# A change to a kernel

A Trainium2 kernel in raw Bass for eight cores. Each change is traced through the code before it is run; then its result is given, and at the end why.

## The inputs

From the reference program:

~~~python
kernel_name = 'mk_adaln_d1_jaxref_1024_3e96fd'
def setup_inputs(seed: int = 0):
    np.random.seed(seed)
    _w = jnp.asarray
    def _L0_attn_setup():
        import jax, jax.numpy as jnp
        import numpy as np
        B, N, DIM = (2, 2048, 1024)
        H = 16
        HD = DIM // H
        key = jax.random.key(seed)
        ks = jax.random.split(key, 4)
        x = jax.random.normal(ks[0], (B, N, DIM), dtype=jnp.float32)
        w_qkv = jax.random.normal(ks[1], (DIM, 3 * DIM), dtype=jnp.float32) / np.sqrt(DIM)
        w_proj = jax.random.normal(ks[2], (DIM, DIM), dtype=jnp.float32) / np.sqrt(DIM)
        b_proj = jax.random.normal(ks[3], (DIM,), dtype=jnp.float32) * 0.01
        return {'x': x, 'w_qkv': w_qkv, 'w_proj': w_proj, 'b_proj': b_proj}
    _L0_attn_in = _L0_attn_setup()
    def _L0_ffn_setup():
        import jax, jax.numpy as jnp
        import numpy as np
        BLOCK = 16
        _GRID = jnp.array([0.0, 0.5, 1.0, 1.5, 2.0, 3.0, 4.0, 6.0], dtype=jnp.float32)
        _MID = jnp.array([0.25, 0.75, 1.25, 1.75, 2.5, 3.5, 5.0], dtype=jnp.float32)
        def fp4_quant_dequant(x):
            shape = x.shape
            xb = x.reshape(shape[:-1] + (shape[-1] // BLOCK, BLOCK))
            scale = jnp.max(jnp.abs(xb), axis=-1, keepdims=True) / 6.0
            scale = jnp.maximum(scale, jnp.float32(1e-12))
            xn = xb / scale
            idx = jnp.searchsorted(_MID, jnp.abs(xn))
            q = _GRID[idx] * jnp.sign(xn) * scale
            return q.reshape(shape)
        def fp4_linear(x, w):
            xq = fp4_quant_dequant(x)
            wq = fp4_quant_dequant(w)
            return jnp.einsum('bsk,nk->bsn', xq, wq)
        key = jax.random.key(seed)
        k1, k2, k3, k4 = jax.random.split(key, 4)
        H, I = (1024, 2816)
        x = jax.random.normal(k1, (4, 4096, H), dtype=jnp.float32)
        w_gate = jax.random.normal(k2, (I, H), dtype=jnp.float32) * 0.02
        w_up = jax.random.normal(k3, (I, H), dtype=jnp.float32) * 0.02
        w_down = jax.random.normal(k4, (H, I), dtype=jnp.float32) * 0.02
        return {'x': x, 'w_gate': w_gate, 'w_up': w_up, 'w_down': w_down}
    _L0_ffn_in = _L0_ffn_setup()
    _L0_c = _w((lambda *s: np.random.randn(*s).astype(np.float32) * 0.05)(4, 1024))
    _L0_wmod = _w((lambda *s: np.random.randn(*s).astype(np.float32) * 0.05)(1024, 6 * 1024) * (1024 ** -0.5))
    _d = {
        "L0_attn_x": _L0_attn_in["x"],
        "L0_attn_w_qkv": _L0_attn_in["w_qkv"],
        "L0_attn_w_proj": _L0_attn_in["w_proj"],
        "L0_attn_b_proj": _L0_attn_in["b_proj"],
        "L0_ffn_w_gate": _L0_ffn_in["w_gate"],
        "L0_ffn_w_up": _L0_ffn_in["w_up"],
        "L0_ffn_w_down": _L0_ffn_in["w_down"],
        "L0_c": _L0_c,
        "L0_wmod": _L0_wmod,
    }
    _x0 = _d["L0_attn_x"]
    _d["L0_attn_x"] = jax.random.normal(jax.random.fold_in(jax.random.key(seed), 1), (4, 4096, 1024), dtype=_x0.dtype)
    del _x0
    return _d
~~~

## The kernel

This version passes the check below. Parts that the changes do not touch are left out, as marked.

~~~python
import contextlib
import numpy as np
import concourse.bass as bass
import concourse.mybir as mybir
from concourse.bass_utils import run_bass_kernel_spmd
F32 = mybir.dt.float32
BF16 = mybir.dt.bfloat16
I32 = mybir.dt.int32
ALU = mybir.AluOpType
AF = mybir.ActivationFunctionType
AX = mybir.AxisListType.X
P = 128
N, D, NH, FI = 4096, 1024, 16, 2816
SL = 512
T = N // 2
KC = D // P
NSL = N // SL
KT = N // P
FIC = FI // P
QS = 512
NQS = T // QS
TH = T // 2
NPP = NH // 2
NB = NPP * NQS
QN = 2048
NMP = 16
HG = [(0, 8), (8, 8), (16, 4), (20, 2)]
def build():
    nc = bass.Bass("TRN2", target_bir_lowering=False)
    x_in = nc.dram_tensor("x", [D, N], F32, kind="ExternalInput").ap()
    wqkv_in = nc.dram_tensor("wqkv", [D, 3 * D], F32, kind="ExternalInput").ap()
    wproj_in = nc.dram_tensor("wproj", [D, D], F32, kind="ExternalInput").ap()
    bproj_in = nc.dram_tensor("bproj", [P, KC], F32, kind="ExternalInput").ap()
    cvec_in = nc.dram_tensor("cvec", [P, D], F32, kind="ExternalInput").ap()
    wmod_in = nc.dram_tensor("wmod", [P, 6 * KC, D], F32, kind="ExternalInput").ap()
    wgate_in = nc.dram_tensor("wgate", [P, KC, FI], F32, kind="ExternalInput").ap()
    wup_in = nc.dram_tensor("wup", [P, KC, FI], F32, kind="ExternalInput").ap()
    wdown_in = nc.dram_tensor("wdown", [P, FIC, D], F32, kind="ExternalInput").ap()
    ident_in = nc.dram_tensor("ident", [P, P], F32, kind="ExternalInput").ap()
    ind_in = nc.dram_tensor("ind", [4, P], F32, kind="ExternalInput").ap()
    out_dram = nc.dram_tensor("out", [D, T], F32, kind="ExternalOutput").ap()
    vscr = nc.dram_tensor("vscr", [NPP, P, KT, 130], BF16, kind="Internal").ap()
    sscr = nc.dram_tensor("sscr", [2, 1024], F32, kind="Internal").ap()
    rscr = nc.dram_tensor("rscr", [2, 2, 1024], BF16, kind="Internal").ap()
    wq_dr = nc.dram_tensor("wq_dr", [33, P, QN], BF16, kind="Internal").ap()
# ... lines 46 to 48 left out
    vscr_k = vscr.rearrange("a p k m -> k p a m")
    es = contextlib.ExitStack()
    def sb(name, shape, dt, stack=None):
        return (stack or es).enter_context(nc.sbuf_tensor(name, shape, dt))
    def psum(name, parts, free, stack):
        banks = -(-free * 4 // 2048)
        return stack.enter_context(nc.psum_tensor(name, [parts, banks * 512], F32))
    def sem(name):
        return es.enter_context(nc.semaphore(name))
    def sems(name, n):
        return [sem(f"{name}{i}") for i in range(n)]
# ... lines 60 to 64 left out
    modc = sb("modc", [P, 6 * KC], F32)
# ... lines 66 to 85 left out
        wm = sb("wm", [P, 2 * KC, D], F32, mA)
# ... lines 87 to 100 left out
    with contextlib.ExitStack() as m1:
        wv_sb = sb("wv", [P, KC, D], BF16, m1)
        xb1 = sb("xbf", [P, KC, SL], BF16, m1)
        rstd1 = sb("rstdf", [P, SL], F32, m1)
        nmr1 = sb("nmrf", [P, SL], F32, m1)
        csil = sb("csil", [P, D], F32, m1)
        xs = [sb(f"xs{i}", [P, KC, SL], F32, m1) for i in range(3)]
        xsq1 = sb("xsqf", [P, KC, SL], BF16, m1)
        vst = [sb(f"vst{i}", [P, NH * 65], BF16, m1) for i in range(2)]
        scr1 = sb("scr1", [P, 2, D], F32, m1)
        mean1 = [psum(f"mean1_{i}", P, SL, m1) for i in range(2)]
        ex21 = [psum(f"ex21_{i}", P, SL, m1) for i in range(2)]
        v_ps = [psum(f"v_ps{i}", P, 512, m1) for i in range(2)]
        aux = [psum(f"aux{i}", P, 512, m1) for i in range(2)]
    with contextlib.ExitStack() as m3:
        O = sb("O", [P, KC, T], BF16, m3)
        vb = [sb(f"vb{i}", [P, KT, 130], BF16, m3) for i in range(2)]
        pbuf = [sb(f"pb{i}", [P, 1024], BF16, m3) for i in range(4)]
        wtile = [sb(f"wtile{i}", [P, QN], F32, m3) for i in range(2)]
        wqp = sb("wqp", [P, QN], F32, m3)
        wqr = sb("wqr", [P, QN], BF16, m3)
        wqs = [sb(f"wqs{i}", [P, 512], F32, m3) for i in range(2)]
        wout = [sb(f"wout{i}", [P, QN], BF16, m3) for i in range(2)]
        sst = [sb(f"sst{i}", [P, 1024], F32, m3) for i in range(2)]
        s_ps = [psum(f"s_ps{i}", P, 1024, m3) for i in range(2)]
        pv_ps = psum("pv_ps", 65, 1024, m3)
# ... lines 127 to 147 left out
    WP = ([(src[:, :, 256 * j:256 * (j + 1)], 8, 256, wq_dr[2 * j + u])
# ... lines 149 to 152 left out
             for m in range(2)])
    NWP = len(WP)
    WD0 = [22, 26, 30, 32]
    YB = [(2, 3, 2, 4) if b % 4 < 3 else (1, 2, 1, 7) for b in range(NB)]
    PIECE_BLOCK = [min((2 * NMP + 1 + 9 * (i + 1) - 1) // 11, NB - 1) for i in range(NWP)]
    s_bar = sem("s_bar")
    d_cc, d_bp, d_id, d_ind = sem("d_cc"), sem("d_bp"), sem("d_id"), sem("d_ind")
    d_wm = sems("d_wm", 4)
    d_x = sems("d_x", 3)
    d_wv = sem("d_wv")
    d_wqk = sems("d_wqk", 2)
    s_silu, s_mod, s_cast, s_xsq, s_stat, s_m2a, s_vara, s_rsa, s_ya, s_h = (
        sem(n) for n in ("s_silu", "s_mod", "s_cast", "s_xsq", "s_stat", "s_m2a", "s_vara", "s_rsa", "s_ya", "s_h"))
    s_one, s_v, s_vd, s_va_ = sem("s_one"), sem("s_v"), sem("s_vd"), sem("s_va_")
    d_vs = sems("d_vs", 2)
    s_prj, s_pev, s_sq, s_nrm, s_nmx = (sem(n) for n in ("s_prj", "s_pev", "s_sq", "s_nrm", "s_nmx"))
    s_kq, s_ktr, s_kp, s_kb, s_negc = (sem(n) for n in ("s_kq", "s_ktr", "s_kp", "s_kb", "s_negc"))
    d_v = sems("d_v", 2)
    s_S, s_E, s_PV, s_oev = (sem(n) for n in ("s_S", "s_E", "s_PV", "s_oev"))
    d_s1, d_s2, d_s3, d_s4 = sems("d_s1_", 2), sems("d_s2_", 2), sems("d_s3_", 2), sems("d_s4_", 2)
    s_rec, s_bc, s_on = sem("s_rec"), sem("s_bc"), sem("s_on")
# ... lines 174 to 177 left out
        sem(n) for n in ("s_xb", "s_st", "s_m2", "s_va", "s_rs2", "s_y", "s_h2", "s_h2q"))
# ... lines 179 to 181 left out
    def barrier(e, k):
        e.drain().then_inc(s_bar, 1)
        e.wait_ge(s_bar, 5 * k)
    def act_table(e, set_id):
        e.add_instruction(mybir.InstLoadActFuncSet(
            name=nc.get_next_instruction_name(), act_func_set_id=set_id, ins=[], outs=[]))
    TI = [(w, s) for s in range(4) for w in (1, 0)] + [(1, s) for s in range(4, NSL)]
    T0 = [2 * s if s < 4 else 4 + s for s in range(NSL)] + [12]
    NU = 2 * FIC
    HP = [(c0, n, m) for c0, n in HG for m in range(n // 2)]
    HP0 = [0, 4, 8, 10, 11]
    def prog_sync(e):
        e.dma_start(csil[:], cvec_in[:]).then_inc(d_cc, 16)
        e.dma_start(xs[0][:], xr[:, :, 0:SL]).then_inc(d_x[0], 16)
        for i in range(2):
            e.dma_start(wm[:, 4 * i:4 * (i + 1), :], wmod_in[:, 4 * i:4 * (i + 1), :]).then_inc(d_wm[i], 16)
        e.dma_start(ident[:], ident_in[:]).then_inc(d_id, 16)
        e.dma_start(bpcol[:], bproj_in[:]).then_inc(d_bp, 16)
        for s in range(1, 3):
            e.dma_start(xs[s][:], xr[:, :, SL * s:SL * (s + 1)]).then_inc(d_x[s], 16)
        def store_v(kt):
            e.wait_ge(s_vd, kt + 1)
            e.wait_ge(s_va_, kt + 1)
            e.dma_start(vscr_k[kt], vst[kt % 2][:].rearrange("p (a m) -> p a m", a=NPP)).then_inc(d_vs[kt % 2], 16)
        for s in range(NSL):
            if s + 3 < NSL:
                e.wait_ge(s_h, s + 1)
                e.dma_start(xs[s % 3][:], xr[:, :, SL * (s + 3):SL * (s + 4)]).then_inc(d_x[s % 3], 16)
            for kt in range(4 * s, 4 * s + 4):
                store_v(kt)
        for i in range(2):
            e.wait_ge(d_vs[i], 16 * (KT // 2))
        barrier(e, 1)
        def load_v(pp):
            e.dma_start(vb[pp % 2][:], vscr[pp]).then_inc(d_v[pp % 2], 16)
        def gather_sums(k):
            b = k % 2
            e.wait_ge(s_oev, k + 1)
            e.dma_start(sscr[b:b + 1, :], sst[b][64:65, :]).then_inc(d_s1[b], 16)
            e.wait_ge(d_s1[b], 16 * (k // 2 + 1))
            e.dma_start(rsum[b][:], sscr[b].rearrange("(p j) -> p j", j=8)).then_inc(d_s2[b], 16)
        def spread_rec(k):
            b = k % 2
            e.wait_ge(s_rec, k + 1)
            e.dma_start(rscr[b].rearrange("t (p j) -> p t j", j=8), rhl[b][:]).then_inc(d_s3[b], 16)
            e.wait_ge(d_s3[b], 16 * (k // 2 + 1))
            e.dma_start(rrow[b][:], rscr[b].rearrange("t (h n) -> (t h) n", h=2)).then_inc(d_s4[b], 16)
# ... lines 229 to 252 left out
        def load_gu(n):
            th, j = divmod(n, 11)
            if n >= 2:
                e.wait_ge(s_gu, NU * ((n - 2) // 11) + 4 * ((n - 2) % 11) + 4)
            e.dma_start(wgu[n % 2][:], wq_dr[2 * j:2 * j + 2].rearrange("u p n -> p u n")).then_inc(d_wg[n % 2], 16)
# ... lines 258 to 281 left out
    def prog_gpsimd(e):
        e.dma_start(ind4[:], ind_in[:]).then_inc(d_ind, 16)
        def load_wqk(pp):
            if pp >= 2:
                e.wait_ge(s_prj, 12 * (pp - 1))
            for u in range(2):
                e.dma_start(wqk[pp % 2][:, :, P * u:P * (u + 1)],
                            wqkv_r[:, :, D * u + P * pp:D * u + P * (pp + 1)]).then_inc(d_wqk[pp % 2], 16)
        for i in range(4):
            e.wait_ge(d_wm[i], 16)
        e.dma_start(wv_sb[:], wqkv_r[:, :, 2 * D:3 * D]).then_inc(d_wv, 16)
        load_wqk(0)
        load_wqk(1)
        barrier(e, 1)
        def load_piece(i):
            if i >= 2:
                e.wait_ge(s_pq, i - 1)
            if i < NMP:
                e.dma_start(wtile[i % 2][:].rearrange("p (r k) -> p r k", r=2),
                            wmod_in[:, 2 * KC + 2 * i:2 * KC + 2 * i + 2, :]).then_inc(d_pw[i % 2], 16)
            else:
                src, n, w, _ = WP[i - NMP]
                e.dma_start(wtile[i % 2][:, 0:n * w].rearrange("p (c n) -> p c n", c=n),
                            src).then_inc(d_pw[i % 2], 16)
        nxt = 0
        for pp in range(NPP):
            if pp + 2 < NPP:
                load_wqk(pp + 2)
            if pp == NPP - 1:
                e.wait_ge(s_S, KT * NQS * (NPP - 1))
                for kc in range(KC):
                    e.dma_start(wpj[kc], wproj_in[P * kc:P * (kc + 1), :]).then_inc(d_wpj, 16)
# ... lines 314 to 317 left out
        barrier(e, 3)
    def prog_scalar(e):
        act_table(e, 18)
        for i in range(2, 4):
            e.dma_start(wm[:, 4 * i:4 * (i + 1), :], wmod_in[:, 4 * i:4 * (i + 1), :]).then_inc(d_wm[i], 16)
        e.wait_ge(d_cc, 16)
        e.activation(csil[:], csil[:], AF.Silu).then_inc(s_silu, 1)
        act_table(e, 6)
        def squares(s):
            e.wait_ge(d_x[s % 3], 16 * (s // 3 + 1))
            if s >= 1:
                e.wait_ge(s_stat, s)
            e.activation(xsq1[:], xs[s % 3][:], AF.Square).then_inc(s_xsq, 1)
        def rstd_first(s):
            e.wait_ge(s_stat, s + 1)
            if s >= 1:
                e.wait_ge(s_ya, 4 * s)
            e.activation(rstd1[:], mean1[s % 2][:], AF.Square).then_inc(s_m2a, 1)
            e.wait_ge(s_vara, s + 1)
            e.activation(rstd1[:], rstd1[:], AF.Ln, bias=eps5[:], scale=1.0)
            e.drain()
            e.activation(rstd1[:], rstd1[:], AF.Exp, scale=-0.5).then_inc(s_rsa, 1)
        def affine(s, g):
            e.wait_ge(s_ya, 4 * s + g + 1)
            for c in (2 * g, 2 * g + 1):
                i = e.activation(h[:, c, SL * s:SL * (s + 1)], xs[s % 3][:, c, :], AF.Identity,
                                 bias=sa[:, c:c + 1], scale=ca1[:, c:c + 1])
            if g == 3:
                i.then_inc(s_h, 1)
        def evict_v(kt):
            e.wait_ge(s_v, 2 * kt + 2)
            if kt >= 2:
                e.wait_ge(d_vs[kt % 2], 16 * (kt // 2))
            e.copy(vst[kt % 2][:].rearrange("p (h m) -> p h m", m=65)[:, 8:16, 0:64],
                   v_ps[1][:].rearrange("p (h m) -> p h m", m=64)).then_inc(s_va_, 1)
        def bound(pp):
            e.wait_ge(s_kb, pp + 1)
            e.activation(nsq[:], aux[1][:, 256:257], AF.Ln, bias=eps30[:], scale=1.0)
            e.drain()
            e.activation(nsq[:], nsq[:], AF.Exp, scale=0.5)
            e.drain()
            e.activation(negc[pp % 2][:], nsq[:], AF.Identity, scale=-0.125).then_inc(s_negc, 1)
        squares(0)
        rstd_first(0)
        e.wait_ge(s_mod, 1)
        for g in range(4):
            affine(0, g)
        squares(1)
        e.wait_ge(s_one, 1)
        for s in range(NSL):
            nxt = s + 1 < NSL
# ... lines 369 to 384 left out
        for b in range(NB):
            pp, qs = divmod(b, NQS)
            for kt in range(KT):
                G = KT * b + kt
                e.wait_ge(s_S, G + 1)
                if G >= 4:
                    e.wait_ge(s_PV, G - 3)
                e.activation(pbuf[G % 4][:], s_ps[G % 2][:], AF.Exp,
                             bias=negc[pp % 2][:], scale=0.125).then_inc(s_E, 1)
                if qs == NQS - 1 and kt == 29 and pp + 1 < NPP:
                    bound(pp + 1)
        barrier(e, 2)
        def moments(jj):
            qs, oc = divmod(jj, KC)
            xs = x_own[:, oc, QS * qs:QS * (qs + 1)]
            e.wait_ge(s_pjev, jj + 1)
            if jj >= 2:
                e.wait_ge(s_st, jj - 1)
            e.copy(xb[jj % 2][:], xs)
            e.activation(xsq[jj % 2][:], xs, AF.Square).then_inc(s_xb, 1)
        def rstd_of(qs):
            b = qs % 2
            e.wait_ge(s_st, KC * (qs + 1))
            if qs >= 2:
                e.wait_ge(s_y, 2 * (qs - 1))
            e.activation(rstd[b][:], mean_ps[b][:], AF.Square).then_inc(s_m2, 1)
            e.wait_ge(s_va, qs + 1)
            e.activation(rstd[b][:], rstd[b][:], AF.Ln, bias=eps5[:], scale=1.0)
            e.drain()
            e.activation(rstd[b][:], rstd[b][:], AF.Exp, scale=-0.5).then_inc(s_rs2, 1)
        def modulate(k):
            y = (qt, qp)[k % 2][:].rearrange("p (c n) -> p c n", c=KC)
            e.wait_ge(s_y, k + 1)
            for c in range(KC):
                i = e.activation(h2q[:, c, 256 * k:256 * (k + 1)], y[:, c, :], AF.Identity,
                                 bias=sbm[:, c:c + 1], scale=cb1[:, c:c + 1])
            i.then_inc(s_h2, 1)
# ... lines 422 to 440 left out
    def prog_vector(e):
        def quant(x_ap, out_ap, n, w, t, p, r, s6, rc):
            t3, p3, r3 = (v.rearrange("p (c n) -> p c n", c=n) for v in (t, p, r))
            m, sh = s6[:, 0:w], rc[:, 0:w]
            e.tensor_reduce(m, x_ap.rearrange("p c n -> p n c"), AX, ALU.max, apply_absolute_value=True)
            e.drain()
            yield
            step = 1
            while step < 16 // n:
                e.stream_shuffle(sh, m, [q ^ step for q in range(32)])
                e.drain()
                e.tensor_tensor(m, m, sh, ALU.max)
                e.drain()
                step *= 2
            e.tensor_scalar(m, m, 1.0 / 6.0, 1e-12, ALU.mult, ALU.max)
            e.drain()
            yield
            e.reciprocal(sh, m)
            e.drain()
            yield
            e.tensor_tensor(t3, x_ap, sh[:, None, :].broadcast_to([P, n, w]), ALU.mult)
            e.drain()
            yield
            e.tensor_scalar(p.bitcast(I32), t.bitcast(I32), 0x7fffffff, None, ALU.bitwise_and)
            e.drain()
            yield
            e.tensor_scalar(p, p, 1.0001, 4194304.0, ALU.max, ALU.mult)
            e.drain()
            yield
            e.tensor_tensor(t, t, p, ALU.add)
            e.drain()
            yield
            e.tensor_tensor(r, t, p, ALU.subtract)
            e.drain()
            yield
            e.tensor_tensor(out_ap, r3, m[:, None, :].broadcast_to([P, n, w]), ALU.mult)
            e.drain()
            yield
# ... lines 479 to 483 left out
        e.drain()
        e.memset(ind2[0:64, 0:1], 1.0)
        e.memset(ind2[64:128, 1:2], 1.0)
        for b in range(2):
            i = e.memset(vst[b][:].rearrange("p (h m) -> p h m", m=65)[:, :, 64:65], 1.0)
        i.then_inc(s_one, 1)
        def cast(s):
            e.wait_ge(d_x[s % 3], 16 * (s // 3 + 1))
            if s >= 1:
                e.wait_ge(s_stat, s)
            e.tensor_copy(xb1[:], xs[s % 3][:]).then_inc(s_cast, 1)
        def variance(s):
            e.wait_ge(s_m2a, s + 1)
            e.tensor_tensor(rstd1[:], ex21[s % 2][:], rstd1[:], ALU.subtract).then_inc(s_vara, 1)
            e.wait_ge(s_rsa, s + 1)
            e.scalar_tensor_tensor(nmr1[:], mean1[s % 2][:], -1.0, rstd1[:], ALU.mult, ALU.mult)
            e.drain()
        def normalise1(s, g):
            y = xs[s % 3][:, 2 * g:2 * g + 2, :]
            if g == 0:
                e.wait_ge(s_xsq, s + 1)
            e.tensor_tensor(y, y, rstd1[:, None, :].broadcast_to([P, 2, SL]), ALU.mult)
            e.drain()
            e.tensor_tensor(y, y, nmr1[:, None, :].broadcast_to([P, 2, SL]), ALU.add).then_inc(s_ya, 1)
        def evict_v(kt):
            e.wait_ge(s_v, 2 * kt + 1)
            if kt >= 2:
                e.wait_ge(d_vs[kt % 2], 16 * (kt // 2))
            e.tensor_copy(vst[kt % 2][:].rearrange("p (h m) -> p h m", m=65)[:, 0:8, 0:64],
                          v_ps[0][:].rearrange("p (h m) -> p h m", m=64)).then_inc(s_vd, 1)
        def evict_tile(t):
            pp, i = divmod(t, 12)
            w, s = TI[i]
            dst = (qb, kb)[w][pp % 2][:, SL * s:SL * (s + 1)]
            e.wait_ge(s_prj, t + 1)
            e.tensor_copy(dst, aux[t % 2][:]).then_inc(s_pev, 1)
            e.drain()
            if t >= 2:
                e.wait_ge(s_nrm, t - 1)
            e.tensor_tensor(sq[t % 2][:], dst, dst, ALU.mult).then_inc(s_sq, 1)
        def norm_max(t):
            pp, i = divmod(t, 12)
            w, s = TI[i]
            col = s if w else 8 + s
            e.wait_ge(s_nrm, t + 1)
            e.tensor_reduce(nall[pp % 2][:, col:col + 1], aux[t % 2][:, 0:8], AX, ALU.max).then_inc(s_nmx, 1)
        def pair_max(pp):
            e.drain()
            e.tensor_reduce(kq[:, 0:1], nall[pp % 2][:, 0:8], AX, ALU.max)
            e.tensor_reduce(kq[:, 1:2], nall[pp % 2][:, 8:12], AX, ALU.max).then_inc(s_kq, 1)
        def pair_product(pp):
            e.wait_ge(s_ktr, pp + 1)
            e.tensor_reduce(smallf[0:1, 0:2], aux[1][0:1, 0:256].rearrange("o (a n) -> o a n", a=2), AX, ALU.max)
            e.drain()
            e.tensor_tensor(smallf[0:1, 2:3], smallf[0:1, 0:1], smallf[0:1, 1:2], ALU.mult).then_inc(s_kp, 1)
        cast(0)
        e.wait_ge(s_silu, 1)
        for r in range(0, 2 * KC, 2):
            if r % 4 == 0:
                e.wait_ge(d_wm[r // 4], 16)
            e.tensor_tensor(scr1[:], wm[:, r:r + 2, :], csil[:, None, :].broadcast_to([P, 2, D]), ALU.mult)
            e.drain()
            e.tensor_reduce(modc[:, r:r + 2], scr1[:], AX, ALU.add)
            e.drain()
        e.drain()
        e.tensor_scalar(ca1[:], modc[:, KC:2 * KC], 1.0, None, ALU.add).then_inc(s_mod, 1)
        variance(0)
        for g in range(4):
# ... lines 552 to 577 left out
        def side_work():
            for i in range(NMP):
                e.wait_ge(d_pw[i % 2], 16 * (i // 2 + 1))
                j = 2 * KC + 2 * i
                prod = wqp[:].rearrange("p (r k) -> p r k", r=2)
                e.tensor_tensor(prod, wtile[i % 2][:].rearrange("p (r k) -> p r k", r=2),
                                csil[:, None, :].broadcast_to([P, 2, D]), ALU.mult).then_inc(s_pq, 1)
                e.drain()
                yield
                e.tensor_reduce(modc[:, j:j + 2], prod, AX, ALU.add)
                e.drain()
                yield
            e.drain()
            e.tensor_scalar(cb1[:], modc[:, 4 * KC:5 * KC], 1.0, None, ALU.add)
            for lo, dst in ((2 * KC, gacol), (5 * KC, gbcol)):
                src, sg = modc[:, lo:lo + KC], smallf[:, 8:8 + KC]
                e.scalar_tensor_tensor(dst[:], src, -1.0, src, ALU.mult, ALU.max)
                e.tensor_scalar(sg, src, 0.0, 2.0, ALU.is_ge, ALU.mult)
                e.drain()
                e.tensor_scalar(sg, sg, -1.0, None, ALU.add)
                e.tensor_scalar(dst[:], dst[:], 0.25, None, ALU.max)
                e.drain()
                e.tensor_tensor(dst[:], dst[:], sg, ALU.mult)
                e.drain()
            e.wait_ge(d_bp, 16)
            e.tensor_tensor(gabp[:], gacol[:], bpcol[:], ALU.mult)
            yield
            for i in range(NWP):
                _, n, w, _ = WP[i]
                j = NMP + i
                e.wait_ge(d_pw[j % 2], 16 * (j // 2 + 1))
                if i >= 2:
                    e.wait_ge(d_pws[i % 2], 16 * (i // 2))
                x3, o3 = (v[:, 0:n * w].rearrange("p (c n) -> p c n", c=n) for v in (wtile[j % 2], wout[i % 2]))
                steps = quant(x3, o3, n, w, wtile[j % 2][:, 0:n * w], wqp[:, 0:n * w], wqr[:, 0:n * w],
                              wqs[0][:], wqs[1][:])
                for _ in range(8):
                    next(steps)
                    yield
                next(steps)
                e.memset(smallf[0:1, 16:17], 0.0).then_inc(s_pq, 1)
                e.memset(smallf[0:1, 17:18], 0.0).then_inc(s_pwq, 1)
                yield
        def evict_block(k):
            pp, qs = divmod(k, NQS)
            e.wait_ge(s_PV, KT * (k + 1))
            for hi in range(2):
                e.tensor_copy(O[64 * hi:64 * hi + 64, pp, QS * qs:QS * (qs + 1)],
                              pv_ps[0:64, 512 * hi:512 * (hi + 1)])
            e.tensor_copy(sst[k % 2][64:65, :], pv_ps[64:65, :]).then_inc(s_oev, 1)
        def reciprocals(k):
            b = k % 2
            e.wait_ge(d_s2[b], 16 * (k // 2 + 1))
            e.reciprocal(rf[:], rsum[b][:])
            e.drain()
            e.tensor_copy(rhl[b][:, 0, :], rf[:])
            e.drain()
            e.tensor_tensor(rhl[b][:, 1, :], rf[:], rhl[b][:, 0, :], ALU.subtract).then_inc(s_rec, 1)
        def scale_block(k):
            pp, qs = divmod(k, NQS)
            o = O[:, pp, QS * qs:QS * (qs + 1)]
            e.wait_ge(s_bc, k + 1)
            e.tensor_tensor(o, o, aux[k % 2][:], ALU.mult).then_inc(s_on, 1)
        side = side_work()
        for b in range(NB):
            pp, qs = divmod(b, NQS)
            t = 12 * (pp + 1) + 3 * qs
            tiles = pp + 1 < NPP
            if b >= 1:
                evict_block(b - 1)
            if tiles:
                evict_tile(t)
            for _ in range(YB[b][0]):
                next(side, None)
            if b >= 1:
                reciprocals(b - 1)
            if tiles:
                norm_max(t)
                evict_tile(t + 1)
            for _ in range(YB[b][1]):
                next(side, None)
            if tiles:
                evict_tile(t + 2)
                norm_max(t + 1)
            for _ in range(YB[b][2]):
                next(side, None)
            if b >= 1:
                scale_block(b - 1)
            if tiles:
                norm_max(t + 2)
                if qs == NQS - 1:
                    pair_max(pp + 1)
                    pair_product(pp + 1)
            if b >= NB - 3:
                e.wait_ge(d_xr, 16 * NQS)
                for c in range(3 * (b - NB + 3), min(3 * (b - NB + 3) + 3, KC)):
                    e.tensor_scalar(x_own[:, c, :], x_own[:, c, :], gabp[:, c:c + 1], None, ALU.add)
            for _ in range(YB[b][3]):
                next(side, None)
        for _ in side:
            pass
        evict_block(NB - 1)
        barrier(e, 2)
        def residual(jj):
            qs, oc = divmod(jj, KC)
            xs = x_own[:, oc, QS * qs:QS * (qs + 1)]
            e.wait_ge(s_pj, jj + 1)
            e.scalar_tensor_tensor(xs, pj_ps[jj % 2][:], gacol[:, oc:oc + 1], xs,
                                   ALU.mult, ALU.add).then_inc(s_pjev, 1)
        def spread(qs):
            b = qs % 2
            e.wait_ge(s_m2, qs + 1)
            e.tensor_tensor(rstd[b][:], ex2_ps[b][:], rstd[b][:], ALU.subtract).then_inc(s_va, 1)
            e.wait_ge(s_rs2, qs + 1)
            e.scalar_tensor_tensor(nmr[b][:], mean_ps[b][:], -1.0, rstd[b][:], ALU.mult, ALU.mult)
            e.drain()
        def normalise(k):
            b, lo = (k // 2) % 2, 256 * (k % 2)
            y = (qt, qp)[k % 2][:].rearrange("p (c n) -> p c n", c=KC)
            if k >= 2:
                e.wait_ge(s_h2, k - 1)
            e.tensor_tensor(y, x_own[:, :, 256 * k:256 * (k + 1)],
                            rstd[b][:, None, lo:lo + 256].broadcast_to([P, KC, 256]), ALU.mult)
            e.drain()
            e.tensor_tensor(y, y, nmr[b][:, None, lo:lo + 256].broadcast_to([P, KC, 256]),
                            ALU.add).then_inc(s_y, 1)
# ... lines 704 to 720 left out
        def quant_x(k):
            xs = h2q[:, :, 256 * k:256 * (k + 1)]
            yield from quant(xs, xs, KC, 256, qt[:], qp[:], qr[:], qs_[0][:], qs_[1][:])
            e.memset(smallf[0:1, 9:10], 0.0).then_inc(s_h2q, 1)
        def quant_h(k):
            c0, n, m = HP[k]
            w = QN // n
            hs = hq[:, c0:c0 + n, w * m:w * (m + 1)]
            yield from quant(hs, hs, n, w, qt[:], qp[:], qr[:], qs_[0][:], qs_[1][:])
            e.memset(smallf[0:1, 10:11], 0.0).then_inc(s_hq, 1)
        def multiply(n):
            th, u = divmod(n, NU)
            c, s = divmod(u, 2)
            e.wait_ge(s_si, n + 1)
            if th == 1 and u == 0:
                e.wait_ge(s_dn, KC)
            e.tensor_tensor(hq[:, c, QS * s:QS * (s + 1)], silu_sb[n % 2][:], u_ps[n % 2][:],
                            ALU.mult).then_inc(s_mu, 1)
        def down(m):
            th, oc = divmod(m, KC)
            e.wait_ge(s_dn, m + 1)
            for s in range(2):
                xs = x_own[:, oc, TH * th + QS * s:TH * th + QS * (s + 1)]
                e.scalar_tensor_tensor(xs, dn_ps[2 * (m % 2) + s][:], gbcol[:, oc:oc + 1], xs,
                                       ALU.mult, ALU.add).then_inc(s_res, 1)
        def chain(gens):
            for g in gens:
                yield from g
        for _ in chain([quant_x(k) for k in range(4)]):
# ... lines 750 to 765 left out
    def prog_tensor(e):
# ... lines 767 to 776 left out
        def value(kt, half):
            if kt >= 1:
                e.wait_ge((s_vd, s_va_)[half], kt)
            for kc in range(KC):
                i = e.matmul(v_ps[half][:], h[:, kc, P * kt:P * (kt + 1)], wv_sb[:, kc, 512 * half:512 * (half + 1)],
                             start=(kc == 0), stop=(kc == KC - 1))
            i.then_inc(s_v, 1)
        def project(t, lo, hi):
            pp, i = divmod(t, 12)
            w, s = TI[i]
            if lo == 0:
                e.wait_ge(d_wqk[pp % 2], 32 * (pp // 2 + 1))
                if t >= 2:
                    e.wait_ge(s_nmx, t - 1)
                if pp >= 1 and i == 1:
                    e.wait_ge(s_negc, pp)
            for kc in range(lo, hi):
                j = e.matmul(aux[t % 2][:], wqk[pp % 2][:, kc, P * w:P * (w + 1)], h[:, kc, SL * s:SL * (s + 1)],
                             start=(kc == 0), stop=(kc == KC - 1))
            if hi == KC:
                j.then_inc(s_prj, 1)
        def norm(t):
            e.wait_ge(s_sq, t + 1)
            for u in range(4):
                i = e.matmul(aux[t % 2][:, 2 * u:2 * u + 2], sq[t % 2][:, P * u:P * (u + 1)], ind2[:],
                             start=True, stop=True)
            i.then_inc(s_nrm, 1)
        def pair_rows(pp):
            e.wait_ge(s_kq, pp + 1)
            for u in range(2):
                i = e.matmul(aux[1][0:1, P * u:P * (u + 1)], kq[:, u:u + 1], ident[:], start=True, stop=True)
            i.then_inc(s_ktr, 1)
        def pair_spread(pp):
            e.wait_ge(s_kp, pp + 1)
            e.matmul(aux[1][:, 256:257], ones1x[:], smallf[0:1, 2:3], start=True, stop=True).then_inc(s_kb, 1)
# ... lines 812 to 830 left out
        def score(G):
            b, kt = divmod(G, KT)
            pp, qs = divmod(b, NQS)
            u = pp % 2
            if b % NQS == 0 and kt == 0:
                e.wait_ge(s_pev, 12 * (pp + 1))
            if G >= 2:
                e.wait_ge(s_E, G - 1)
            e.matmul(s_ps[G % 2][:, 0:512], kb[u][0:64, P * kt:P * (kt + 1)],
                     qb[u][0:64, QS * qs:QS * (qs + 1)], start=True, stop=True, tile_position=(0, 0))
            e.matmul(s_ps[G % 2][:, 512:1024], kb[u][64:128, P * kt:P * (kt + 1)],
                     qb[u][64:128, QS * qs:QS * (qs + 1)], start=True, stop=True,
                     tile_position=(64, 0)).then_inc(s_S, 1)
        def weigh(G):
            b, kt = divmod(G, KT)
            pp = b // NQS
            if kt == 0:
                if b % NQS == 0:
                    e.wait_ge(d_v[pp % 2], 16 * (pp // 2 + 1))
                if b >= 1:
                    e.wait_ge(s_oev, b)
            e.wait_ge(s_E, G + 1)
            e.matmul(pv_ps[:, 0:512], vb[pp % 2][:, kt, 0:65], pbuf[G % 4][:, 0:512],
                     start=(kt == 0), stop=(kt == KT - 1))
            e.matmul(pv_ps[:, 512:1024], vb[pp % 2][:, kt, 65:130], pbuf[G % 4][:, 512:1024],
                     start=(kt == 0), stop=(kt == KT - 1)).then_inc(s_PV, 1)
        def spread_block(k):
            e.wait_ge(d_s4[k % 2], 16 * (k // 2 + 1))
            if k >= 1:
                e.wait_ge(s_on, k - 1)
            if 3 * (k + 1) + 12 < 12 * NPP:
                e.wait_ge(s_nmx, 3 * (k + 1) + 14)
            else:
                e.wait_ge(s_negc, NPP)
            e.matmul(aux[k % 2][:], ind4[:], rrow[k % 2][:], start=True, stop=True).then_inc(s_bc, 1)
        e.wait_ge(d_ind, 16)
        for b in range(NB):
            pp, qs = divmod(b, NQS)
            last = qs == NQS - 1
            t = 12 * (pp + 1) + 3 * qs
            PB, PC = (((3, 3, 2), (3, 3, 2)) if last else ((2, 2, 2, 2), (2, 2, 2, 2)))
            for j in range(KT // 2):
                G = KT * b + 2 * j
                score(G)
                score(G + 1)
                if j == 1 and pp + 1 < NPP:
                    if b >= 2:
                        e.wait_ge(s_on, b - 1)
                    project(t, 0, KC)
                if G >= 2:
                    weigh(G - 2)
                    weigh(G - 1)
                if pp + 1 < NPP:
                    if 2 <= j < 2 + len(PB):
                        lo = sum(PB[:j - 2])
                        project(t + 1, lo, lo + PB[j - 2])
                    if j == 4:
                        norm(t)
                    jc = 2 + len(PB)
                    if jc <= j < jc + len(PC):
                        lo = sum(PC[:j - jc])
                        project(t + 2, lo, lo + PC[j - jc])
                    if j == (7 if last else 8):
                        norm(t + 1)
                    if j == (9 if last else 12):
                        norm(t + 2)
                if j == (10 if last else 11) and b >= 1:
                    spread_block(b - 1)
                if last and pp + 1 < NPP:
                    if j == 12:
                        pair_rows(pp + 1)
                    if j == 14:
                        pair_spread(pp + 1)
        weigh(KT * NB - 2)
        weigh(KT * NB - 1)
        barrier(e, 2)
        def out_project(jj):
            qs, oc = divmod(jj, KC)
            if oc == 0:
                e.wait_ge(s_on, NB - NQS + 1 + qs)
            if jj >= 2:
                e.wait_ge(s_pjev, jj - 1)
# ... lines 913 to 916 left out
        def moments(jj):
            qs, oc = divmod(jj, KC)
            b = qs % 2
            e.wait_ge(s_xb, jj + 1)
            if oc == 0 and qs >= 2:
                e.wait_ge(s_y, 2 * (qs - 1))
            e.matmul(mean_ps[b][:], mean128[:], xb[jj % 2][:], start=(oc == 0), stop=(oc == KC - 1))
            e.matmul(ex2_ps[b][:], mean128[:], xsq[jj % 2][:], start=(oc == 0),
                     stop=(oc == KC - 1)).then_inc(s_st, 1)
# ... lines 926 to 987 left out
_NC_CACHE = {}
def _get_nc():
    if "nc" not in _NC_CACHE:
        _NC_CACHE["nc"] = build()
    return _NC_CACHE["nc"]
def kernel(L0_attn_x, L0_attn_w_qkv, L0_attn_w_proj, L0_attn_b_proj,
# ... lines 994 to 1008 left out
    ind = np.tile(np.repeat(np.eye(2, dtype=np.float32), 64, axis=1), (2, 1))
# ... lines 1010 to 1013 left out
    for core in range(8):
# ... lines 1015 to 1028 left out
    for core in range(8):
# ... lines 1030 to 1034 left out
~~~

## The check

Each version is built for the chip and then run in the instruction-level simulator with its race detector on. The run must end, and the outputs must be finite and agree with the reference within bounds. A version can fail by a data race, a semaphore race, a deadlock, NaN or inf, wrong values, a read of memory that it has not written, or a refusal by the build. The simulator fills memory that was never written with NaN and refuses most reads of bytes that still belong to an earlier tile.

## Change 1, to the kernel above

~~~diff
--- before.py
+++ after.py
@@ -24,6 +24,7 @@
 NB = NPP * NQS
 QN = 2048
 NMP = 16
+NPB = 6
 HG = [(0, 8), (8, 8), (16, 4), (20, 2)]
 def build():
     nc = bass.Bass("TRN2", target_bir_lowering=False)
@@ -106,19 +107,20 @@
         csil = sb("csil", [P, D], F32, m1)
         xs = [sb(f"xs{i}", [P, KC, SL], F32, m1) for i in range(3)]
         xsq1 = sb("xsqf", [P, KC, SL], BF16, m1)
-        vst = [sb(f"vst{i}", [P, NH * 65], BF16, m1) for i in range(2)]
-        scr1 = sb("scr1", [P, 2, D], F32, m1)
+        vst = [sb(f"vst{i}", [P, NH * 65], BF16, m1) for i in range(4)]
+        scr1_t = sb("scr1", [P, 2, D], F32, m1)
         mean1 = [psum(f"mean1_{i}", P, SL, m1) for i in range(2)]
         ex21 = [psum(f"ex21_{i}", P, SL, m1) for i in range(2)]
         v_ps = [psum(f"v_ps{i}", P, 512, m1) for i in range(2)]
         aux = [psum(f"aux{i}", P, 512, m1) for i in range(2)]
+    scr1 = scr1_t[:]
+    scr2 = xb1[:].rearrange("p c n -> p (c n)").bitcast(F32).rearrange("p (r k) -> p r k", r=2)
     with contextlib.ExitStack() as m3:
         O = sb("O", [P, KC, T], BF16, m3)
         vb = [sb(f"vb{i}", [P, KT, 130], BF16, m3) for i in range(2)]
-        pbuf = [sb(f"pb{i}", [P, 1024], BF16, m3) for i in range(4)]
+        pbuf = [sb(f"pb{i}", [P, 1024], BF16, m3) for i in range(NPB)]
         wtile = [sb(f"wtile{i}", [P, QN], F32, m3) for i in range(2)]
         wqp = sb("wqp", [P, QN], F32, m3)
-        wqr = sb("wqr", [P, QN], BF16, m3)
         wqs = [sb(f"wqs{i}", [P, 512], F32, m3) for i in range(2)]
         wout = [sb(f"wout{i}", [P, QN], BF16, m3) for i in range(2)]
         sst = [sb(f"sst{i}", [P, 1024], F32, m3) for i in range(2)]
@@ -153,7 +155,7 @@
              for m in range(2)])
     NWP = len(WP)
     WD0 = [22, 26, 30, 32]
-    YB = [(2, 3, 2, 4) if b % 4 < 3 else (1, 2, 1, 7) for b in range(NB)]
+    YB = [(2, 3, 2, 4) if b % 4 < 3 else (2, 2, 1, 6) for b in range(NB)]
     PIECE_BLOCK = [min((2 * NMP + 1 + 9 * (i + 1) - 1) // 11, NB - 1) for i in range(NWP)]
     s_bar = sem("s_bar")
     d_cc, d_bp, d_id, d_ind = sem("d_cc"), sem("d_bp"), sem("d_id"), sem("d_ind")
@@ -164,7 +166,8 @@
     s_silu, s_mod, s_cast, s_xsq, s_stat, s_m2a, s_vara, s_rsa, s_ya, s_h = (
         sem(n) for n in ("s_silu", "s_mod", "s_cast", "s_xsq", "s_stat", "s_m2a", "s_vara", "s_rsa", "s_ya", "s_h"))
     s_one, s_v, s_vd, s_va_ = sem("s_one"), sem("s_v"), sem("s_vd"), sem("s_va_")
-    d_vs = sems("d_vs", 2)
+    d_vs = sems("d_vs", 4)
+    s_pr, s_red = sem("s_pr"), sem("s_red")
     s_prj, s_pev, s_sq, s_nrm, s_nmx = (sem(n) for n in ("s_prj", "s_pev", "s_sq", "s_nrm", "s_nmx"))
     s_kq, s_ktr, s_kp, s_kb, s_negc = (sem(n) for n in ("s_kq", "s_ktr", "s_kp", "s_kb", "s_negc"))
     d_v = sems("d_v", 2)
@@ -192,9 +195,9 @@
     HP0 = [0, 4, 8, 10, 11]
     def prog_sync(e):
         e.dma_start(csil[:], cvec_in[:]).then_inc(d_cc, 16)
+        for i in range(0, 4, 2):
+            e.dma_start(wm[:, 4 * i:4 * (i + 1), :], wmod_in[:, 4 * i:4 * (i + 1), :]).then_inc(d_wm[i], 16)
         e.dma_start(xs[0][:], xr[:, :, 0:SL]).then_inc(d_x[0], 16)
-        for i in range(2):
-            e.dma_start(wm[:, 4 * i:4 * (i + 1), :], wmod_in[:, 4 * i:4 * (i + 1), :]).then_inc(d_wm[i], 16)
         e.dma_start(ident[:], ident_in[:]).then_inc(d_id, 16)
         e.dma_start(bpcol[:], bproj_in[:]).then_inc(d_bp, 16)
         for s in range(1, 3):
@@ -202,15 +205,15 @@
         def store_v(kt):
             e.wait_ge(s_vd, kt + 1)
             e.wait_ge(s_va_, kt + 1)
-            e.dma_start(vscr_k[kt], vst[kt % 2][:].rearrange("p (a m) -> p a m", a=NPP)).then_inc(d_vs[kt % 2], 16)
+            e.dma_start(vscr_k[kt], vst[kt % 4][:].rearrange("p (a m) -> p a m", a=NPP)).then_inc(d_vs[kt % 4], 16)
         for s in range(NSL):
             if s + 3 < NSL:
                 e.wait_ge(s_h, s + 1)
                 e.dma_start(xs[s % 3][:], xr[:, :, SL * (s + 3):SL * (s + 4)]).then_inc(d_x[s % 3], 16)
             for kt in range(4 * s, 4 * s + 4):
                 store_v(kt)
-        for i in range(2):
-            e.wait_ge(d_vs[i], 16 * (KT // 2))
+        for i in range(4):
+            e.wait_ge(d_vs[i], 16 * (KT // 4))
         barrier(e, 1)
         def load_v(pp):
             e.dma_start(vb[pp % 2][:], vscr[pp]).then_inc(d_v[pp % 2], 16)
@@ -287,8 +290,7 @@
             for u in range(2):
                 e.dma_start(wqk[pp % 2][:, :, P * u:P * (u + 1)],
                             wqkv_r[:, :, D * u + P * pp:D * u + P * (pp + 1)]).then_inc(d_wqk[pp % 2], 16)
-        for i in range(4):
-            e.wait_ge(d_wm[i], 16)
+        e.wait_ge(d_x[0], 16)
         e.dma_start(wv_sb[:], wqkv_r[:, :, 2 * D:3 * D]).then_inc(d_wv, 16)
         load_wqk(0)
         load_wqk(1)
@@ -318,7 +320,7 @@
         barrier(e, 3)
     def prog_scalar(e):
         act_table(e, 18)
-        for i in range(2, 4):
+        for i in range(1, 4, 2):
             e.dma_start(wm[:, 4 * i:4 * (i + 1), :], wmod_in[:, 4 * i:4 * (i + 1), :]).then_inc(d_wm[i], 16)
         e.wait_ge(d_cc, 16)
         e.activation(csil[:], csil[:], AF.Silu).then_inc(s_silu, 1)
@@ -346,9 +348,9 @@
                 i.then_inc(s_h, 1)
         def evict_v(kt):
             e.wait_ge(s_v, 2 * kt + 2)
-            if kt >= 2:
-                e.wait_ge(d_vs[kt % 2], 16 * (kt // 2))
-            e.copy(vst[kt % 2][:].rearrange("p (h m) -> p h m", m=65)[:, 8:16, 0:64],
+            if kt >= 4:
+                e.wait_ge(d_vs[kt % 4], 16 * (kt // 4))
+            e.copy(vst[kt % 4][:].rearrange("p (h m) -> p h m", m=65)[:, 8:16, 0:64],
                    v_ps[1][:].rearrange("p (h m) -> p h m", m=64)).then_inc(s_va_, 1)
         def bound(pp):
             e.wait_ge(s_kb, pp + 1)
@@ -357,12 +359,17 @@
             e.activation(nsq[:], nsq[:], AF.Exp, scale=0.5)
             e.drain()
             e.activation(negc[pp % 2][:], nsq[:], AF.Identity, scale=-0.125).then_inc(s_negc, 1)
+        for i in range(KC):
+            e.wait_ge(s_pr, i + 1)
+            for r in range(2):
+                row = (scr1, scr2)[i % 2][:, r, :]
+                e.activation(row, row, AF.Copy, accum_out=modc[:, 2 * i + r:2 * i + r + 1]).then_inc(s_red, 1)
         squares(0)
         rstd_first(0)
+        squares(1)
         e.wait_ge(s_mod, 1)
         for g in range(4):
             affine(0, g)
-        squares(1)
         e.wait_ge(s_one, 1)
         for s in range(NSL):
             nxt = s + 1 < NSL
@@ -386,12 +393,14 @@
             pp, qs = divmod(b, NQS)
             for kt in range(KT):
                 G = KT * b + kt
+                if kt == 0 and qs == 0:
+                    e.wait_ge(s_negc, pp + 1)
                 e.wait_ge(s_S, G + 1)
-                if G >= 4:
-                    e.wait_ge(s_PV, G - 3)
-                e.activation(pbuf[G % 4][:], s_ps[G % 2][:], AF.Exp,
+                if G >= NPB:
+                    e.wait_ge(s_PV, G - NPB + 1)
+                e.activation(pbuf[G % NPB][:], s_ps[G % 2][:], AF.Exp,
                              bias=negc[pp % 2][:], scale=0.125).then_inc(s_E, 1)
-                if qs == NQS - 1 and kt == 29 and pp + 1 < NPP:
+                if qs == NQS - 1 and kt == 30 and pp + 1 < NPP:
                     bound(pp + 1)
         barrier(e, 2)
         def moments(jj):
@@ -484,7 +493,7 @@
         e.drain()
         e.memset(ind2[0:64, 0:1], 1.0)
         e.memset(ind2[64:128, 1:2], 1.0)
-        for b in range(2):
+        for b in range(4):
             i = e.memset(vst[b][:].rearrange("p (h m) -> p h m", m=65)[:, :, 64:65], 1.0)
         i.then_inc(s_one, 1)
         def cast(s):
@@ -507,9 +516,9 @@
             e.tensor_tensor(y, y, nmr1[:, None, :].broadcast_to([P, 2, SL]), ALU.add).then_inc(s_ya, 1)
         def evict_v(kt):
             e.wait_ge(s_v, 2 * kt + 1)
-            if kt >= 2:
-                e.wait_ge(d_vs[kt % 2], 16 * (kt // 2))
-            e.tensor_copy(vst[kt % 2][:].rearrange("p (h m) -> p h m", m=65)[:, 0:8, 0:64],
+            if kt >= 4:
+                e.wait_ge(d_vs[kt % 4], 16 * (kt // 4))
+            e.tensor_copy(vst[kt % 4][:].rearrange("p (h m) -> p h m", m=65)[:, 0:8, 0:64],
                           v_ps[0][:].rearrange("p (h m) -> p h m", m=64)).then_inc(s_vd, 1)
         def evict_tile(t):
             pp, i = divmod(t, 12)
@@ -536,16 +545,16 @@
             e.tensor_reduce(smallf[0:1, 0:2], aux[1][0:1, 0:256].rearrange("o (a n) -> o a n", a=2), AX, ALU.max)
             e.drain()
             e.tensor_tensor(smallf[0:1, 2:3], smallf[0:1, 0:1], smallf[0:1, 1:2], ALU.mult).then_inc(s_kp, 1)
+        e.wait_ge(s_silu, 1)
+        for i in range(KC):
+            if i % 2 == 0:
+                e.wait_ge(d_wm[i // 2], 16)
+            if i >= 2:
+                e.wait_ge(s_red, 2 * (i - 1))
+            e.tensor_tensor((scr1, scr2)[i % 2], wm[:, 2 * i:2 * i + 2, :],
+                            csil[:, None, :].broadcast_to([P, 2, D]), ALU.mult).then_inc(s_pr, 1)
+        e.wait_ge(s_red, 2 * KC)
         cast(0)
-        e.wait_ge(s_silu, 1)
-        for r in range(0, 2 * KC, 2):
-            if r % 4 == 0:
-                e.wait_ge(d_wm[r // 4], 16)
-            e.tensor_tensor(scr1[:], wm[:, r:r + 2, :], csil[:, None, :].broadcast_to([P, 2, D]), ALU.mult)
-            e.drain()
-            e.tensor_reduce(modc[:, r:r + 2], scr1[:], AX, ALU.add)
-            e.drain()
-        e.drain()
         e.tensor_scalar(ca1[:], modc[:, KC:2 * KC], 1.0, None, ALU.add).then_inc(s_mod, 1)
         variance(0)
         for g in range(4):
@@ -609,7 +618,7 @@
                 if i >= 2:
                     e.wait_ge(d_pws[i % 2], 16 * (i // 2))
                 x3, o3 = (v[:, 0:n * w].rearrange("p (c n) -> p c n", c=n) for v in (wtile[j % 2], wout[i % 2]))
-                steps = quant(x3, o3, n, w, wtile[j % 2][:, 0:n * w], wqp[:, 0:n * w], wqr[:, 0:n * w],
+                steps = quant(x3, o3, n, w, wtile[j % 2][:, 0:n * w], wqp[:, 0:n * w], wtile[j % 2][:, 0:n * w],
                               wqs[0][:], wqs[1][:])
                 for _ in range(8):
                     next(steps)
@@ -621,10 +630,7 @@
         def evict_block(k):
             pp, qs = divmod(k, NQS)
             e.wait_ge(s_PV, KT * (k + 1))
-            for hi in range(2):
-                e.tensor_copy(O[64 * hi:64 * hi + 64, pp, QS * qs:QS * (qs + 1)],
-                              pv_ps[0:64, 512 * hi:512 * (hi + 1)])
-            e.tensor_copy(sst[k % 2][64:65, :], pv_ps[64:65, :]).then_inc(s_oev, 1)
+            e.tensor_copy(sst[k % 2][0:65, :], pv_ps[:]).then_inc(s_oev, 1)
         def reciprocals(k):
             b = k % 2
             e.wait_ge(d_s2[b], 16 * (k // 2 + 1))
@@ -635,45 +641,55 @@
             e.tensor_tensor(rhl[b][:, 1, :], rf[:], rhl[b][:, 0, :], ALU.subtract).then_inc(s_rec, 1)
         def scale_block(k):
             pp, qs = divmod(k, NQS)
-            o = O[:, pp, QS * qs:QS * (qs + 1)]
             e.wait_ge(s_bc, k + 1)
-            e.tensor_tensor(o, o, aux[k % 2][:], ALU.mult).then_inc(s_on, 1)
+            for hi in range(2):
+                i = e.tensor_tensor(O[64 * hi:64 * hi + 64, pp, QS * qs:QS * (qs + 1)],
+                                    sst[k % 2][0:64, 512 * hi:512 * (hi + 1)],
+                                    aux[k % 2][64 * hi:64 * hi + 64, :], ALU.mult)
+            i.then_inc(s_on, 1)
+        def work(n):
+            for _ in range(n):
+                next(side, None)
         side = side_work()
         for b in range(NB):
             pp, qs = divmod(b, NQS)
+            last = qs == NQS - 1
             t = 12 * (pp + 1) + 3 * qs
             tiles = pp + 1 < NPP
             if b >= 1:
                 evict_block(b - 1)
+            if b >= 1 and (b - 1) // NQS + 1 < NPP and qs >= 1:
+                norm_max(t - 1)
             if tiles:
                 evict_tile(t)
-            for _ in range(YB[b][0]):
-                next(side, None)
+            work(YB[b][0])
             if b >= 1:
                 reciprocals(b - 1)
             if tiles:
                 norm_max(t)
                 evict_tile(t + 1)
-            for _ in range(YB[b][1]):
-                next(side, None)
-            if tiles:
+            work(YB[b][1])
+            if tiles and last:
                 evict_tile(t + 2)
                 norm_max(t + 1)
-            for _ in range(YB[b][2]):
-                next(side, None)
+                work(YB[b][2])
+                norm_max(t + 2)
+                pair_max(pp + 1)
+                pair_product(pp + 1)
+            elif tiles:
+                norm_max(t + 1)
+                work(YB[b][2])
+            else:
+                work(YB[b][2])
             if b >= 1:
                 scale_block(b - 1)
-            if tiles:
-                norm_max(t + 2)
-                if qs == NQS - 1:
-                    pair_max(pp + 1)
-                    pair_product(pp + 1)
+            if tiles and not last:
+                evict_tile(t + 2)
             if b >= NB - 3:
                 e.wait_ge(d_xr, 16 * NQS)
                 for c in range(3 * (b - NB + 3), min(3 * (b - NB + 3) + 3, KC)):
                     e.tensor_scalar(x_own[:, c, :], x_own[:, c, :], gabp[:, c:c + 1], None, ALU.add)
-            for _ in range(YB[b][3]):
-                next(side, None)
+            work(YB[b][3])
         for _ in side:
             pass
         evict_block(NB - 1)
@@ -850,9 +866,9 @@
                 if b >= 1:
                     e.wait_ge(s_oev, b)
             e.wait_ge(s_E, G + 1)
-            e.matmul(pv_ps[:, 0:512], vb[pp % 2][:, kt, 0:65], pbuf[G % 4][:, 0:512],
+            e.matmul(pv_ps[:, 0:512], vb[pp % 2][:, kt, 0:65], pbuf[G % NPB][:, 0:512],
                      start=(kt == 0), stop=(kt == KT - 1))
-            e.matmul(pv_ps[:, 512:1024], vb[pp % 2][:, kt, 65:130], pbuf[G % 4][:, 512:1024],
+            e.matmul(pv_ps[:, 512:1024], vb[pp % 2][:, kt, 65:130], pbuf[G % NPB][:, 512:1024],
                      start=(kt == 0), stop=(kt == KT - 1)).then_inc(s_PV, 1)
         def spread_block(k):
             e.wait_ge(d_s4[k % 2], 16 * (k // 2 + 1))
@@ -867,40 +883,48 @@
         for b in range(NB):
             pp, qs = divmod(b, NQS)
             last = qs == NQS - 1
+            tiles = pp + 1 < NPP
             t = 12 * (pp + 1) + 3 * qs
-            PB, PC = (((3, 3, 2), (3, 3, 2)) if last else ((2, 2, 2, 2), (2, 2, 2, 2)))
+            PB, PC = (((2, 2, 2, 2), (2, 2, 2, 2)) if last else ((1, 1, 2, 1, 1, 2), (1, 1, 2, 1, 1, 2)))
+            jc = 3 + len(PB)
             for j in range(KT // 2):
                 G = KT * b + 2 * j
                 score(G)
                 score(G + 1)
-                if j == 1 and pp + 1 < NPP:
+                if j == 0 and G >= 2:
+                    weigh(G - 2)
+                    weigh(G - 1)
+                    if tiles and qs >= 1:
+                        norm(t - 1)
+                if j == 1 and tiles:
                     if b >= 2:
                         e.wait_ge(s_on, b - 1)
                     project(t, 0, KC)
-                if G >= 2:
+                if j == 2:
+                    weigh(G - 4)
+                    weigh(G - 3)
+                if j >= 2:
                     weigh(G - 2)
                     weigh(G - 1)
-                if pp + 1 < NPP:
-                    if 2 <= j < 2 + len(PB):
-                        lo = sum(PB[:j - 2])
-                        project(t + 1, lo, lo + PB[j - 2])
+                if tiles:
                     if j == 4:
                         norm(t)
-                    jc = 2 + len(PB)
+                    if 3 <= j < jc:
+                        lo = sum(PB[:j - 3])
+                        project(t + 1, lo, lo + PB[j - 3])
                     if jc <= j < jc + len(PC):
                         lo = sum(PC[:j - jc])
                         project(t + 2, lo, lo + PC[j - jc])
-                    if j == (7 if last else 8):
+                    if j == (8 if last else 10):
                         norm(t + 1)
-                    if j == (9 if last else 12):
+                    if last and j == 12:
                         norm(t + 2)
-                if j == (10 if last else 11) and b >= 1:
+                    if last and j == 13:
+                        pair_rows(pp + 1)
+                    if last and j == 14:
+                        pair_spread(pp + 1)
+                if j == (15 if last else 13) and b >= 1:
                     spread_block(b - 1)
-                if last and pp + 1 < NPP:
-                    if j == 12:
-                        pair_rows(pp + 1)
-                    if j == 14:
-                        pair_spread(pp + 1)
         weigh(KT * NB - 2)
         weigh(KT * NB - 1)
         barrier(e, 2)
~~~

### Trace

**Step 1. The hunks in order.**
- `NPB = 6`: the `pbuf` ring goes from 4 to 6 slots.
- m1: `vst` goes from 2 to 4, `scr1` becomes an AP, and `scr2` is an fp32 view of `xb1`. m3: `wqr` goes, `pbuf` grows.
- `YB` for every fourth block becomes (2,2,1,6). `d_vs` has 4 semaphores; `s_pr` and `s_red` are new.
- Sync and scalar split `d_wm` by parity. The `vst` ring is indexed mod 4. GpSimd waits on `d_x[0]` instead of every `d_wm`.
- Scalar sums the modulation rows; `squares(1)` moves up; a wait on `s_negc` is added; `bound` moves to kt 30.
- Vector: products alternate `scr1` and `scr2`; `quant` gets `wtile` as `r`; `evict_block` writes `sst`; `scale_block` writes `O` from `sst`; the third tile of a non-last block is evicted late.
- Tensor: `weigh`, `project`, `norm` and `spread_block` move to other j.

**Step 2. Space.** The m1 tail is added up per partition: wv 16384, xbf 8192, rstd and nmr 4096, csil 4096, xs 49152, xsq 8192, vst 4×2080=8320, scr1 8192, in all 106624 bytes. m3: O 32768, vb 16640, pbuf 12288, wtile 16384, wqp 8192, wqs 4096, wout 8192, sst 8192, in all 106752. Old m3 had the same total (pbuf 8192 plus wqr 4096). So m1 stays below a size that already fits from the same base.

**Step 3. Does `csil` survive?** It sits at bytes 28672 to 32767, which is `O` pair 7 in m3. Side work reads it only for the first 32 units, about three blocks. `O` pair 7 is first written by `scale_block(28)` in block 29, on the same engine. That is far apart, with the explicit `e.drain()` that follows each of those reads in `side_work` between them.

**Step 4. Modulation.** Product i=0 goes to `scr1`, i=1 to `scr2`. i=2 waits `s_red`>=2, i=7 waits `s_red`>=12. Each product gives two ACT rows, so 2(i-1) is exactly products 0 to i-2, freeing the slot. `scr2` is 4096 bf16 = 2048 fp32 = [2,1024]. Its bytes become `xb1` in `cast(0)`, which follows `e.wait_ge(s_red, 2 * KC)`. Column 2i+r holds row 2i+r, as before. `d_wm[i // 2]` covers rows 4(i//2) to 4(i//2)+3. `Copy` is in every table set (the Trainium skill's ScalarE page), and the accumulator output is a free-dimension fp32 sum. The ACT read of `modc` in `affine` follows `s_mod`, which follows `s_red` 16.

**Step 5. Startup cycle?** Scalar: sums, `squares(0)`, `rstd_first(0)`, `squares(1)`, then `s_mod`. Vector: products, `cast(0)`, `s_mod`, `variance(0)`. `squares(1)` needs `s_stat`>=1 and `d_x[1]`, both met without `affine`. No cycle. The statistics code on TensorE is left out.

**Step 6. GpSimd's removed waits.** Could `wv` or `wqk` lie over `wm`? The old waits covered only the arrival of `wm`, while VectorE still read it, so they could not have protected such an overlap; the passing code would have raced. `d_x[0]` reaches 32 only after slab 0 is consumed, so 16 means slab 0 has landed.

**Step 7. `vst`.** kt=4 waits `d_vs[0]`>=16, kt=31 waits `d_vs[3]`>=112, and the end waits 128 = 16×8. All four ones columns are set before `s_one`.

**Step 8. `pbuf` and weighing.** Each block: j=0 weighs the previous block's kt 30, 31; j=1 none; j=2 weighs 0 to 3; j=15 weighs 28, 29. The tail does the last two. Can Exp starve PE at j=2? score(5) needs Exp through kt 3. Exp kt 3 needs `s_PV`>=32b-2, already given at j=0. Exp kt 5 needs 32b. Slot G%6 is reused after weigh G-6, which `G - NPB + 1` states.

**Step 9. `aux` banks.** With t=12+3b, tiles t and t+2 use bank b%2; t+1 and `spread_block(b-1)` use the other. b=1: t=15, t+1=16 and spread 0 use bank 0; spread waits `s_nmx`>=17, which includes tile 16. Then b=2 `project(18)` on bank 0 waits `s_on`>=1, so `scale_block(0)` is done. The late `norm(t-1)` at j=0 uses the bank of the preceding block's t+2, and `project(t+1)`, next on that bank, waits `s_nmx`>=t. PB and PC sum to 8 in both forms (j 3-8, 9-14; last 3-6, 7-10).

**Step 10. Last block of a pair, b=3.** t=21 and 23 are in bank 1, 22 in bank 0. VectorE runs norm_max(23), `pair_max`, `pair_product`, then `scale_block(2)`. PE runs norm(23) at j=12, pair_rows 13, pair_spread 14, spread 2 at 15. The orders agree. `bound` after Exp 30 needs `s_kb`, issued before score 30. Next, project(25) on bank 1 waits `s_negc`>=1 for pair 1, whose wait value is tile-pair index 2: `project` uses pp=2 there, so it waits 2. The correction closes it. At b=28 spread 27 waits `s_negc`>=8. VectorE's `norm_max(t - 1)` guard and PE's `tiles and qs >= 1` name the same blocks.

**Step 11. Block-boundary cycle?** At j=0 PE issues the weighs, then `norm(t-1)`, needing `evict_tile` from VectorE's previous pass. That pass needs `project` (j=14) and spread (j=13), already issued. `evict_block` follows, fed by the weighs ahead of `norm`. No cycle. YB still sums to 11, so `PIECE_BLOCK` holds; the store loop in sync is left out.

**Step 12. `quant` in place.** `t - p` goes into `wtile`, drained; the last multiply reads it and drains before the memset that raises `s_pq`. fp32 only removes a rounding.

**Step 13. `sst` and `scale_block`.** `pv_ps` is [65,1024], `sst` rows 0-64 are written whole, row 64 still feeds the gather. The multiply takes one SBUF input at partition 0 and one PSUM input at 64·hi: VectorE may take one PSUM tensor, and the Trainium skill's VectorE page has the refusal compare SBUF inputs only. `sst[k%2]` is rewritten by `evict_block(k+2)`, behind `scale_block(k)` with the explicit drains of `reciprocals(k+1)` between them; `s_bc` follows `s_oev`, ordering the read after the write. `s_on` rides on the second half of a FIFO engine.

**Step 14. The final block.** `evict_block(31)` is followed by `barrier(e, 2)`, and `scale_block(31)` is not printed, so it falls in left-out lines. Its read of `sst[1]` now covers 64 rows after the barrier. Whether a later buffer lies over those bytes is in the left-out layout; nothing printed shows an overlap.

**Step 15. Weighing.** No printed line gives a fault. The riskiest new access is the `sst` read in `scale_block`, closed by `e.wait_ge(s_bc, k + 1)` for every printed call, with block 31 the remaining doubt as a possible data race. The forecast is that the version ends with correct outputs.

Verdict before the run: it passes the check (chance of passing: 72 in 100).

### Result

The version passed the check. It also gave the right result on a Trainium2 chip.

## Why change 1 passed

A near version failed with a data race:

~~~text
RaceCondition: Single-core race (core 0)
READ(negc1) without proper synchronization with prior op WRITE(negc1) which is Activation instruction #280, but this READ is only synchronized with Activation instructions through #279.
Prior Instruction I-1457 : ACT Activation out=[dt.float32@negc1_set:[[1, 128], [1, 1]]] in=[dt.float32@nsq_set:[[1, 128], [1, 1]], 0, -0.125, 0] func=ActivationFunctionType.Identity  update:S[s_negc]++1
Current Instruction I-1463 : ACT Activation out=[dt.bfloat16@pb2_set:[[1024, 128], [1, 1024]]] in=[dt.float32@s_ps0_set:[[1024, 128], [1, 1024]], dt.float32@negc1_set:[[1, 128], [1, 1]], 0.125, 0] func=ActivationFunctionType.Exp  update:S[s_E]++1
~~~

From that version to this one:

~~~diff
--- before.py
+++ after.py
@@ -394,4 +394,6 @@
             for kt in range(KT):
                 G = KT * b + kt
+                if kt == 0 and qs == 0:
+                    e.wait_ge(s_negc, pp + 1)
                 e.wait_ge(s_S, G + 1)
                 if G >= NPB:
~~~

The easiest place to break was `negc`. `bound(pp + 1)` moved from `kt == 29` to `kt == 30`, and its last activation writes `negc[1]`, which the first Exp of pair 1 reads.

That read is G=128: slot 128 % 6 = 2 and bank 128 % 2 = 0, matching `pb2` and `s_ps0` in the message. Its wait `e.wait_ge(s_S, G + 1)` proves only that score(128) ran, and score(128) waits `s_E` >= 127, so Exp through G=126, kt 30.

At `kt == 29` the Identity came before Exp kt 30, so that chain covered it; this protected the passing kernel. At `kt == 30` the Identity follows Exp kt 30 and nothing reaches it. The drain before it likely explains "only synchronized with Activation instructions through #279".

Only Exp kt 31 lies between write and read. Issue order on ACT is not completion, as the message shows: the detector wants a wait or a drain that reaches the writer's completion. The Trainium skill agrees for VectorE, and measured a ScalarE accumulator output read stale as the next op's `scale`.

The added `e.wait_ge(s_negc, pp + 1)` waits for 2, the Identity's own increment. It cannot hang, since `bound(1)` is earlier on the same engine. The near version on a chip: not run.

The trace in hindsight. The forecast was right, but no step tested the decisive access. Step 1 listed the `s_negc` wait and the move to kt 30; step 10 checked only that `s_kb` arrives in time, not the Exp reading `negc` on the writer's engine.

Step 10: "waits s_negc>=1 for pair 1" is false; `project(25)` has pp=2 and waits 2, as the step then corrects.

Step 15: "The riskiest new access is the `sst` read" is false; it was Exp's `negc[1]` read at G=128, which raced without the new wait.

Steps 5 and 14 leaned on left-out lines (statistics, `scale_block(31)`); the pass settles both doubts for the simulator, and the chip run gave right results. The byte sums, 106624 and 106752, recount correctly.

To carry over. When a same-engine writer is moved later in a software-pipelined loop, recount which instruction the reader's semaphore chain proves finished; a chain that trails by two iterations may stop covering a write moved by one.
